# A change to a kernel

A Trainium2 kernel in raw Bass. Each change is traced through the code before it is run; then its result is given, and at the end why.

## The inputs

From the reference program:

~~~python
kernel_name = 'mk_macaron_d1_jaxref_r8_df00b2'
~~~

The reference program's inputs, by name, type and shape:

~~~text
L0_attn_x: float32 [4, 512, 128]
L0_attn_Wq: float32 [128, 128]
L0_attn_Wk: float32 [128, 128]
L0_attn_Wv: float32 [128, 128]
L0_ffn_ln1_g: float32 [128]
L0_ffn_ln1_b: float32 [128]
L0_ffn_ln2_g: float32 [128]
L0_ffn_ln2_b: float32 [128]
L0_ffn_wq: float32 [128, 128]
L0_ffn_bq: float32 [128]
L0_ffn_wk: float32 [128, 128]
L0_ffn_bk: float32 [128]
L0_ffn_wv: float32 [128, 128]
L0_ffn_bv: float32 [128]
L0_ffn_wo: float32 [128, 128]
L0_ffn_bo: float32 [128]
L0_ffn_gate_w: float32 [128, 8]
L0_ffn_gate_b: float32 [8]
L0_ffn_w1: float32 [8, 128, 512]
L0_ffn_b1: float32 [8, 512]
L0_ffn_w2: float32 [8, 512, 128]
L0_ffn_b2: float32 [8, 128]
~~~

## The kernel

This version passes the check below. Parts that the changes do not touch are left out, as marked.

~~~python
from contextlib import ExitStack
import numpy as np
import concourse.bass as bass
from concourse import mybir
F32 = mybir.dt.float32
BF16 = mybir.dt.bfloat16
I32 = mybir.dt.int32
U32 = mybir.dt.uint32
ALU = mybir.AluOpType
ACT = mybir.ActivationFunctionType
AX = mybir.AxisListType
P = 128
B, T = 4, 512
TT = T // P
NT = B * TT
NH, HD = 16, 8
E, F = 8, 512
FC = F // P
EPS = 1e-5
GROUP = 4
GROUPS = NH // GROUP
PARTS = 3
Q_PART = (0, 0, 0, 1, 1, 2)
K_PART = (0, 1, 2, 0, 1, 0)
RUNS = ((0, 3), (3, 2), (5, 1))
STACK = len(Q_PART) * HD
HALF = P // 2
PAIRS = GROUP // 2
# ... lines 29 to 33 left out
VW = HD + 1
# ... lines 35 to 37 left out
STORED = 2 * len(RUNS) * 16
_AT, _W = {}, 0
for _name, _n in (("ident", P), ("wq", P), ("wk", P), ("wv", P), ("wo", P), ("aq", P), ("ak", P), ("av", P),
                  ("bv", P), ("bo", P), ("causal", P), ("before", P), ("ones", P), ("gate_w", E), ("gate_b", E),
                  ("g1", 1), ("b1", 1), ("g2", 1), ("b2", 1), ("bq", 1), ("bk", 1), ("iota", E),
                  ("row", 1), ("dump", COLS), ("base", E),
                  ("upto", E * E), ("tops", E), ("tile", COLS), ("starts", COLS * E)):
    _AT[_name] = (_W, _W + _n)
# ... lines 46 to 52 stand in the diff
CLEAR = BLOCKS * ROW // 12
ROUTED = ((0, 12), (12, NT))
EW = F + FC * P + FC + P
NEXT = {(2, 2): 0, (3, 2): 1, (4, 2): 2}
# ... lines 57 to 62 stand in the diff
    return 16 * (layer * uses(j % DEEP) + j // DEEP + 1)
class Tally:
    def __init__(self, sem):
        self.sem, self.n = sem, 0
    def add(self, ins, by=1):
        ins.then_inc(self.sem, by)
        self.n += by
        return ins
# ... lines 71 to 118 left out
def program(nc, x, params, experts, out):
    with ExitStack() as ctx:
        def sb(name, shape, dt=F32):
            return ctx.enter_context(nc.sbuf_tensor(name, shape, dt))
# ... lines 123 to 129 left out
        X = sb("X", [P, NT, P])
        U = sb("U", [P, NT, P])
        N = sb("N", [P, NT, ROW])
        Nb = sb("Nb", [P, 2, TT, P])
        Y = sb("Y", [P, NT, P])
        stats = sb("stats", [P, NT, 6])
        mv = sb("mv", [P, NT, 2])
        rstd = sb("rstd", [P, NT, 1])
        nhalf = sb("nhalf", [P, NT])
        shift = sb("shift", [P, NT])
        twice = sb("twice", [P, NT, 1])
        hT = sb("hT", [P, 2, T])
        rest = sb("rest", [P, 2, 2, T])
        parts = sb("parts", [P, 2, 2, PARTS, T], BF16)
        Vall = sb("Vall", [P, B, TT * NH * VW])
        Qs = [sb(f"Qs{i}", [P, NH // 2, T], BF16) for i in range(2)]
        Ks = [sb(f"Ks{i}", [P, NH // 2, T], BF16) for i in range(2)]
# ... lines 147 to 156 left out
        tmp = sb("tmp", [P, TT, P])
        yt = sb("yt", [P, DEEP, P])
        xt = sb("xt", [P, DEEP, ROW])
# ... lines 160 to 165 stand in the diff
        gateW = sb("gateW", [P, E])
        gateC = sb("gateC", [P, 1, E])
# ... lines 168 to 190 left out
        W = [flat[:, i * EW:(i + 1) * EW] for i in range(DEEP)]
        AT_p = [flat[:, i * TT * T:(i + 1) * TT * T].rearrange("p (c t) -> p c t", t=T) for i in range(2)]
        AT_pT, AT_q, AT_k = ([flat[:, i * T:(i + 1) * T] for i in (a, a + 1)] for a in (8, 10, 12))
# ... lines 194 to 198 left out
        PS = ctx.enter_context(nc.psum_tensor("PS", [P, 8, T], F32))
        def pr(name, rows=P):
            a, b = _AT[name]
            return par[0:rows, a:b]
        S = {n: sem(n) for n in (
            "x_loaded0", "x_loaded1", "x_loaded2", "x_loaded3", "loaded", "x_stored",
            "v_ones", "ones_ready", "k_ones", "setup_done", "dve_step", "pool_step",
            "stat_done", "rstd_ready", "rows_ready", "hT_filled", "hT_ready", "qkv_filled", "v_read",
            "firsts_ready", "rests_ready", "mids_ready", "q_parts", "k_parts", "parts_stored0", "parts_stored1",
            "qk_loaded0", "qk_loaded1", "qk_loaded2", "qk_loaded3", "qk_loaded4", "qk_loaded5", "qk_loaded6", "qk_loaded7",
# ... lines 209 to 216 left out
        def link(eng, tally, ins):
            tally.add(ins)
            eng.wait_ge(tally.sem, tally.now())
# ... lines 220 to 227 left out
        def _(sp):
# ... lines 229 to 236 left out
            for i in range(2):
                for r in range(2):
                    sp.dma_start(Ks[i][r * HALF + STACK:r * HALF + STACK + PARTS, :, :],
                                 onesb[0:PARTS, :].unsqueeze(1).to_broadcast([PARTS, NH // 2, T])).then_inc(S["k_ones"], 16)
# ... lines 241 to 246 left out
            def load_max(layer, g):
                b, m0 = g // GROUPS, g % GROUPS * PAIRS
                sp.wait_ge(S["maxT_ready"], layer * LAYER_GROUPS + g + 1)
                for r in range(2):
                    rows = r * HALF + STACK
# ... lines 252 to 261 left out
            for layer in range(2):
                for b in range(B):
                    n = layer * B + b
                    for part in range(PARTS):
                        for j, dst in ((0, q_dram), (1, k_dram)):
                            if part < 2:
                                sp.wait_ge(S[("firsts_ready", "mids_ready")[part]], 2 * n + 1 + j)
                            else:
                                sp.wait_ge(S[("q_parts", "k_parts")[j]], n + 1)
# ... lines 271 to 274 left out
                            sp.dma_start(to, src).then_inc(S[f"parts_stored{b % 2}"], 16)
                    if b == 0:
                        sp.wait_ge(S["parts_stored0"], STORED * (2 * layer + 1))
                    load_stacks(layer, b)
                for i in range(2):
                    sp.wait_ge(S[f"parts_stored{i}"], STORED * 2 * (layer + 1))
# ... lines 281 to 310 left out
            for b in range(B):
                sp.wait_ge(S["ffn_done"], B + b + 1)
                sp.dma_start(out[b * T:(b + 1) * T, :].rearrange("(t p) d -> p t d", p=P),
                             X[:, b * TT:(b + 1) * TT, :]).then_inc(S["x_stored"], 16)
            sp.wait_ge(S["x_stored"], 16 * B)
        @block.gpsimd
        def _(pool):
# ... lines 318 to 325 left out
            def inverse_deviations(layer, rows, b):
                t = slice(b * TT, (b + 1) * TT)
                pool.wait_ge(S["stat_done"], stat_number(layer, rows, b))
                link(pool, step, nc.gpsimd.tensor_scalar(rstd[:, t, 0], mv[:, t, 1], EPS, 1.0, ALU.add, ALU.mult))
                nc.gpsimd.tensor_tensor(rstd[:, t, 0], rstd[:, t, 0], nhalf[:, t], ALU.pow).then_inc(S["rstd_ready"], 1)
            def twice_normal(layer, b):
                t = slice(b * TT, (b + 1) * TT)
                pool.wait_ge(S["stat_done"], stat_number(layer, "x", b))
                step.add(nc.gpsimd.tensor_scalar(shift[:, t], mv[:, t, 0], -1.0, None, ALU.mult))
                link(pool, step, nc.gpsimd.tensor_scalar(twice[:, t, 0], mv[:, t, 1], 1.0 + EPS, EPS * EPS, ALU.mult, ALU.add))
                link(pool, step, nc.gpsimd.tensor_tensor(twice[:, t, 0], twice[:, t, 0], nhalf[:, t], ALU.pow))
                nc.gpsimd.tensor_tensor(shift[:, t], shift[:, t], twice[:, t, 0], ALU.mult).then_inc(S["rstd_ready"], 1)
            def last_part(layer, b):
                n = layer * B + b
                pool.wait_ge(S["mids_ready"], 2 * n + 2)
                nc.gpsimd.tensor_tensor(parts[:, b % 2, 1, 2, :], rest[:, b % 2, 1, :], parts[:, b % 2, 1, 1, :],
                                        ALU.subtract).then_inc(S["k_parts"], 1)
            def split_max(layer, g):
                m = M[:, g % 2, :, :].rearrange("p c (r q) -> p (c r) q", q=PAIRS)
                part = Mp[:, g % 2, :, :, :, :].rearrange("p c r a q -> p (c r) a q")
                rest, none = (t[:, :, :].rearrange("p c (r q) -> p (c r) q", q=PAIRS) for t in (Mr, zero))
                pool.wait_ge(S["ring_read"], emptied(layer, ("max", (g + 1) * UNITS - 1, 1)))
                link(pool, step, nc.gpsimd.tensor_tensor(part[:, :, 0, :], m, none, ALU.add))
# ... lines 349 to 354 stand in the diff
                link(pool, step, nc.gpsimd.tensor_tensor(rstd[:, tiles, 0], rstd[:, tiles, 0], nhalf[:, tiles], ALU.pow))
                for t in range(b * TT, (b + 1) * TT):
                    step.add(nc.gpsimd.tensor_scalar(U[:, t, :], X[:, t, :], mv[:, t, 0:1], rstd[:, t, :], ALU.subtract, ALU.mult))
                pool.wait_ge(step.sem, step.now())
                rows = U[:, tiles, :]
                nc.gpsimd.tensor_tensor(rows, rows, pr("bo").unsqueeze(1).to_broadcast([P, TT, P]), ALU.add)\
# ... lines 361 to 368 left out
            for layer in range(2):
# ... lines 370 to 386 left out
                    nc.gpsimd.indirect_dma_start(y_dram, bass.IndirectOffsetOnAxis(tok_out[:, j:j + 1], 0),
                                                 yt[:, j % DEEP, :], None).then_inc(S[f"y_stored{j % DEEP}"], 16)
# ... lines 389 to 394 stand in the diff
            mm = nc.tensor.matmul
            pe.wait_ge(S["loaded"], 16)
# ... lines 397 to 422 stand in the diff
                        mm(PS[:, 7, 0:E], pr("ones"), gateW[:, :], start=True, stop=True)
                        mm(PS[:, 7, E:2 * E], xT[0][:, :], pr("gate_w"), start=True, stop=True).then_inc(S["gates_full"], 1)
            def stage_heads(layer):
                def free_bank(key):
# ... lines 427 to 434 left out
                    elif before[0] == "OT":
# ... lines 436 to 441 left out
                def maxima(e):
# ... lines 443 to 447 left out
                    for r in range(2):
                        rows = slice(r * HALF, r * HALF + STACK)
# ... lines 450 to 452 left out
                def max_columns(g):
                    s = free_bank(("mT", g))
                    pe.wait_ge(S["max_split"], layer * LAYER_GROUPS + g + 1)
                    bank = PS[0:PARTS * GROUP, s, :].bitcast(BF16)
# ... lines 457 to 460 left out
                def scores(e):
                    g, u = divmod(e, UNITS)
                    kc, p = divmod(u, PAIRS)
# ... lines 464 to 467 left out
                    for r in range(2):
                        rows = slice(r * HALF, r * HALF + STACK + PARTS)
# ... lines 470 to 472 left out
                def values(g, kc, half):
                    b, q = g // GROUPS, slice(half * (T // 2), (half + 1) * (T // 2))
                    if half == 0:
                        pe.wait_ge(S["exp_done"], layer * LAYER_UNITS + g * UNITS + PAIRS * (kc + 1) + 2)
# ... lines 477 to 522 left out
                def ranks(part):
# ... lines 524 to 528 left out
                    for t in range(t0):
                        mm(full, allb[:, :], hot[:, t:t + 1, :].to_broadcast([P, n, E]), start=False, stop=False)
                    pe.wait_ge(S["hot_ready"], layer * 2 + part + 1)
                    for t in range(t0, t0 + n - 1):
                        k = t - t0 + 1
                        mm(PS[:, s, k * E:n * E], allb[:, :], hot[:, t:t + 1, :].to_broadcast([P, n - k, E]), start=False, stop=False)
                    mm(PS[:, s, 0:(t1 - t0) * E], beforeb[:, :], hot[:, t0:t1, :].rearrange("p t e -> p (t e)"),
# ... lines 536 to 538 left out
                else:
                    pe.wait_ge(S["a_v_read"], B)
                    pe.wait_ge(S["a_o_read"], B)
                for e in range(LEAD):
                    maxima(e)
# ... lines 544 to 550 stand in the diff
                        max_columns(0)
                if layer == 0:
                    pe.wait_ge(S["k_ones"], 64)
                pe.wait_ge(S["rests_ready"], 2 * B * (layer + 1))
                pe.wait_ge(S["v_read"], B * (layer + 1))
# ... lines 556 to 598 left out
            def stage_experts(layer):
                done = layer * TILES
                def turn(j):
                    i = j % DEEP
                    pe.wait_ge(S[f"xt_loaded{i}"], filled_by(layer, j))
                    nc.tensor.transpose(PS[:, j % 2, 0:P], xt[:, i, 0:P], ident).then_inc(S["xt_full"], 1)
# ... lines 605 to 630 left out
            def stage_attention():
                def front(b, c):
                    hb = hT[:, b % 2, :]
                    if c == 0:
                        pe.wait_ge(S["a_rows"], b + 1)
# ... lines 636 to 639 left out
                        last.then_inc(S["a_hT_filled"], 1)
                    elif c == 1:
# ... lines 642 to 644 left out
                        mm(PS[:, 1, :], pr("aq"), hb, start=True, stop=True).then_inc(S["a_qkv_full"], 1)
                    elif c == 2:
                        mm(PS[:, 0, :], pr("ak"), hb, start=True, stop=True).then_inc(S["a_qkv_full"], 1)
                    else:
                        pe.wait_ge(S["a_qk_read"], 2 * b + 1)
                        for t in range(TT):
                            last = mm(PS[:, 1, t * P:(t + 1) * P], hb[:, t * P:(t + 1) * P], pr("av"), start=True, stop=True)
                        last.then_inc(S["a_qkv_full"], 1)
                def scores(b, c):
                    w, n = (c + 1) * P, b * TT + c
                    if c == 0:
# ... lines 656 to 663 stand in the diff
                    else:
                        pe.wait_ge(S["a_pT_read"], (TT - 1) * b + c + 1)
                def turn(b, c):
                    pe.wait_ge(S["a_exp"], b * TT + c + 1)
                    if b * TT + c >= 2:
                        turned_read((b * TT + c - 2) // TT, (c - 2) % TT)
                    for kc in range(c + 1):
                        last = nc.tensor.transpose(PS[:, 5 + c % 2, kc * P:(kc + 1) * P], AT_p[b % 2][:, c, kc * P:(kc + 1) * P], ident)
                    last.then_inc(S["a_pT_full"], 1)
                def sums(b, c):
                    turned_read(b, c)
# ... lines 675 to 683 stand in the diff
                for c in range(TT):
                    front(0, c)
                for s in range(B + 1):
                    for c in range(TT):
# ... lines 688 to 692 left out
                            front(s + 1, c)
                        if s and c:
# ... lines 695 to 700 stand in the diff
                stage_heads(layer)
                stage_experts(layer)
# ... lines 703 to 705 left out
        def _(act):
            activation = nc.scalar.activation
# ... lines 708 to 747 stand in the diff
                    activation(MT[:, g % 2, :], PS[0:PARTS * GROUP, ring_bank(("mT", g)), :].bitcast(BF16)[:, 0:T],
                               ACT.Copy).then_inc(S["maxT_ready"], 1)
                def take_heads(g):
                    act.wait_ge(S["pv_done"], 2 + (layer * LAYER_GROUPS + g + 1) * TT)
                    activation(oS[:, g % 2, :], PS[:, 6, :], ACT.Copy).then_inc(S["o_read"], 1)
                def outputs_T(b):
                    act.wait_ge(S["ring_full"], filled(layer, ("OT", b)))
                    activation(OT[:, :], PS[:, ring_bank(("OT", b)), :], ACT.Copy).then_inc(S["OT_ready"], 1)
                turned_max(0)
                for e in range(LAYER_UNITS):
# ... lines 758 to 761 left out
                    activation(Pb[:, u, :, :], PS[:, 2 + 2 * (u % 2):4 + 2 * (u % 2), :], ACT.Exp,
                               scale=float(HD) ** -0.5).then_inc(S["exp_done"], 1)
# ... lines 764 to 777 left out
                activation(hT2[:, B - 1, :], PS[:, ring_bank(("uT", B - 1)), :], ACT.Copy).then_inc(S["hT2_ready"], 1)
            def stage_experts(layer):
                for j in range(TILES):
                    act.wait_ge(S["mid_full"], layer * TILES + j + 1)
                    for c in range(FC):
                        last = activation(mid[j % 2][:, c, :], PS[:, 2 + j % 2, c * P:(c + 1) * P], ACT.Relu,
                                          bias=W[j % DEEP][:, 2 * F + c:2 * F + c + 1])
                    last.then_inc(S["mid_ready"], 1)
            def stage_attention():
                def front(b, c):
                    if c == 0:
                        act.wait_ge(S["a_hT_filled"], b + 1)
                        activation(hT[:, b % 2, :], PS[:, 0, :], ACT.Copy).then_inc(S["a_hT_ready"], 1)
                        return
                    act.wait_ge(S["a_qkv_full"], b * 3 + c)
                    if c == 1:
                        activation(AT_q[b % 2], PS[:, 1, :], ACT.Copy, scale=float(P) ** -0.5).then_inc(S["a_qk_read"], 1)
                    elif c == 2:
                        activation(AT_k[b % 2], PS[:, 0, :], ACT.Copy).then_inc(S["a_qk_read"], 1)
                    else:
                        activation(N[:, b * TT:(b + 1) * TT, 0:P], PS[:, 1, :].rearrange("p (t d) -> p t d", d=P), ACT.Copy).then_inc(S["a_v_read"], 1)
                for c in range(TT):
                    front(0, c)
                for s in range(B + 1):
                    for c in range(TT):
                        if s < B:
                            w = (c + 1) * P
                            act.wait_ge(S["a_max"], s * TT + c + 1)
                            activation(AT_p[s % 2][:, c, 0:w], PS[:, 3 + c % 2, 0:w], ACT.Exp, bias=amx[:, s % 2, c:c + 1],
                                       accum_out=asum[:, s, c:c + 1]).then_inc(S["a_exp"], 1)
                        if s and c == TT - 1:
                            act.wait_ge(S["a_pT_full"], (s - 1) * TT + c + 1)
# ... lines 810 to 815 stand in the diff
                stage_experts(layer)
                if layer == 0:
                    stage_attention()
        @block.vector
        def _(dve):
# ... lines 821 to 824 left out
            v.memset(Vall[:, :, :].rearrange("p b (c w) -> p (b c) w", w=VW)[:, :, HD:VW], 1.0).then_inc(S["v_ones"], 1)
            def setup():
                dve.wait_ge(S["loaded"], 16)
                link(dve, step, v.tensor_copy(identb[:, :], pr("ident")))
                v.tensor_scalar(gateW[:, :], pr("gate_w"), pr("g2"), None, ALU.mult)
# ... lines 830 to 835 stand in the diff
                for name, n in (("pv_done", 2), ("exp_done", 2), ("y_ready", 2), ("setup_done", 1)):
                    dve.sem_inc(S[name], n)
            def statistics(layer, rows, b, src):
                for t in range(b * TT, (b + 1) * TT):
                    step.add(v.bn_stats(stats[:, t, :], src[:, t, :]))
                dve.wait_ge(step.sem, step.now())
                for t in range(b * TT, (b + 1) * TT):
                    last = v.bn_aggr(mv[:, t, :], stats[:, t, :])
                last.then_inc(S["stat_done"], 1)
            def normalise(layer, rows, b, dst, src):
                dve.wait_ge(S["rstd_ready"], stat_number(layer, rows, b))
                for c in range(TT):
                    t = b * TT + c
                    last = v.tensor_scalar(dst[:, c, :], src[:, t, :], mv[:, t, 0:1], rstd[:, t, :], ALU.subtract, ALU.mult)
                return last
            def prep_statistics(layer, b):
# ... lines 852 to 874 stand in the diff
                    if layer == 0 and b == 1:
                        setup()
# ... lines 877 to 889 stand in the diff
                    for r in range(2):
                        j = r * PAIRS + p
                        dve.wait_ge(S["ring_full"], filled(layer, ("max", e, r)))
                        v.tensor_reduce(M[:, g % 2, c, j:j + 1], PS[:, ring_bank(("max", e, r)), :], AX.X, ALU.max, negate=True)\
                            .then_inc(S["ring_read"], 1)
                def normalise_heads(g):
                    dve.wait_ge(S["ring_full"], filled(layer, ("oT", g)))
                    bank = PS[:, ring_bank(("oT", g)), :].rearrange("p (c j w) -> p c j w", c=TT, j=GROUP)
                    if g:
                        dve.wait_ge(S["ring_read"], emptied(layer, ("oT", g - 1)))
                    link(dve, step, v.reciprocal(rden[:, :, :, :], bank[:, :, :, HD:HD + 1]))
                    h0 = (g % GROUPS) * GROUP * HD
                    v.tensor_tensor(O[:, :, h0:h0 + GROUP * HD].rearrange("p c (j d) -> p c j d", d=HD),
                                    bank[:, :, :, 0:HD], rden[:, :, :, :].to_broadcast([P, TT, GROUP, HD]),
                                    ALU.mult).then_inc(S["ring_read"], 1)
                def project(b):
# ... lines 906 to 908 left out
                    v.tensor_tensor(Ub, PS[:, ring_bank(("wo", b)), :], Ub, ALU.add).then_inc(S["ring_read"], 1)
# ... lines 910 to 912 left out
                def rows(b):
                    normalise(layer, "ffn", b, N[:, b * TT:(b + 1) * TT, 0:P], U).then_inc(S["n_ready"], 1)
                def means(part):
                    t0, t1 = ROUTED[part]
                    each = [P, t1 - t0, E]
                    dve.wait_ge(S["stat_done"], stat_number(layer, "ffn", t1 // TT - 1))
                    link(dve, step, v.tensor_tensor(L2[:, t0:t1, :], mv[:, t0:t1, 0:1].to_broadcast(each), gateC[:, :, :].to_broadcast(each), ALU.mult))
                def choose(part):
# ... lines 921 to 924 left out
                    bank = PS[:, ring_bank(("lg", part)), 0:(t1 - t0) * E].rearrange("p (t e) -> p t e", e=E)
                    dve.wait_ge(S["ring_full"], filled(layer, ("lg", part)))
                    dve.wait_ge(S["rstd_ready"], stat_number(layer, "ffn", t1 // TT - 1))
                    v.tensor_tensor(Lp, bank, L2p, ALU.subtract).then_inc(S["ring_read"], 1)
# ... lines 929 to 935 left out
                    v.tensor_tensor(hot[:, t0:t1, :], io, mxp.to_broadcast(each), ALU.is_equal).then_inc(S["hot_ready"], 1)
# ... lines 937 to 946 left out
                def tile_table():
# ... lines 948 to 955 left out
                    step.add(v.tensor_reduce(ends[:, :], lowers[:, :, :], AX.X, ALU.add))
                    link(dve, step, v.tensor_tensor(skip[:, :], pr("tops"), nt[:, :], ALU.subtract))
                    link(dve, step, v.tensor_tensor(passed[:, :, :], pr("starts").rearrange("p (j e) -> p j e", e=E),
                                                    ends[:, :].unsqueeze(1).to_broadcast(spread), ALU.is_ge))
                    link(dve, step, v.tensor_tensor(jumps[:, :, :], passed[:, :, :], skip[:, :].unsqueeze(1).to_broadcast(spread), ALU.mult))
                    link(dve, step, v.tensor_reduce(blockf[:, :], jumps[:, :, :], AX.X, ALU.add))
                    v.tensor_tensor(blocki[:, :], blockf[:, :], pr("tile"), ALU.add).then_inc(S["blocks_ready"], 1)
                    step.add(v.tensor_tensor(blockf[:, :], blockf[:, :], pr("tile"), ALU.add))
                    link(dve, step, v.tensor_tensor(step_up[:, :], limit[:, 1:E + 1], limit[:, 0:E], ALU.subtract))
                    link(dve, step, v.tensor_tensor(jumps[:, :, :], passed[:, :, :], step_up[:, :].unsqueeze(1).to_broadcast(spread), ALU.mult))
                    link(dve, step, v.tensor_reduce(lastf[:, :], jumps[:, :, :], AX.X, ALU.add))
                    link(dve, step, v.scalar_tensor_tensor(lastf[:, :], blockf[:, :], float(P), lastf[:, :], ALU.mult, ALU.subtract))
                    link(dve, step, v.tensor_scalar(lastf[:, :], lastf[:, :], pr("row"), limit[:, 0:1], ALU.add, ALU.subtract))
                    link(dve, step, v.scalar_tensor_tensor(dump[:, :], lastf[:, :], 0.0, pr("dump"), ALU.is_ge, ALU.mult))
# ... lines 970 to 980 stand in the diff
                        row_max(e + LEAD)
                    if u == HEADS_AT and g:
# ... lines 983 to 991 left out
                    if e == ROWS_AT[-1]:
                        means(0)
                        rows(0)
# ... lines 995 to 1009 left out
            def stage_experts(layer):
# ... lines 1011 to 1014 left out
                def turned(j):
                    dve.wait_ge(S["xt_full"], done + j + 1)
                    step.add(v.tensor_tensor(tok_out[:, j:j + 1], xt[:, j % DEEP, P:P + 1], dump[:, j:j + 1], ALU.max))
                    v.tensor_scalar(xT[j % 2][:, :], PS[:, j % 2, 0:P], pr("g2"), pr("b2"), ALU.mult, ALU.add).then_inc(S["xT_ready"], 1)
                def result(j):
# ... lines 1020 to 1023 left out
                    v.tensor_tensor(yt[:, i, :], PS[:, 4 + j % 2, 0:P], W[i][:, 2 * F + FC:EW], ALU.add).then_inc(S["y_ready"], 1)
                turned(0)
                turned(1)
                for j in range(TILES):
                    if j + 2 < TILES:
                        turned(j + 2)
                    result(j)
            def add_half(dst, src):
                return v.scalar_tensor_tensor(dst.rearrange("p t d -> p (t d)"), src.rearrange("p t d -> p (t d)"), 0.5,
                                              dst.rearrange("p t d -> p (t d)"), ALU.mult, ALU.add)
            def finish_ffn(layer, b):
                dve.wait_ge(S[f"y_loaded{b}"], 16 * (layer + 1))
                t = slice(b * TT, (b + 1) * TT)
                add_half(X[:, t, :], Y[:, t, :]).then_inc(S["ffn_done"], 1)
            def stage_attention():
                def updated(b):
# ... lines 1040 to 1054 stand in the diff
                    dve.wait_ge(S["a_pT_full"], b * TT + c + 1)
                    v.tensor_copy(AT_pT[c % 2][:, 0:w], PS[:, 5 + c % 2, 0:w]).then_inc(S["a_pT_read"], 1)
                def add_up(b):
# ... lines 1058 to 1073 stand in the diff
                            maxima(s, c)
                        if s and c < TT - 1:
                            turned(s - 1, c)
                        if c == 1 and s >= 2:
# ... lines 1078 to 1085 stand in the diff
                stage_experts(layer)
                if layer == 0:
# ... lines 1088 to 1090 left out
def kernel(**inputs):
# ... lines 1092 to 1095 left out
    for n in ("wq", "wk", "wv", "wo", "gate_w"):
# ... lines 1097 to 1134 left out
~~~

## The check

Each version is built for the chip and then run in the instruction-level simulator with its race detector on. The run must end, and the outputs must be finite and agree with the reference within bounds. A version can fail by a data race, a semaphore race, a deadlock, NaN or inf, wrong values, a read of memory that it has not written, or a refusal by the build. The simulator fills memory that was never written with NaN and refuses most reads of bytes that still belong to an earlier tile. The race detector takes semaphore waits and drains, with what follows from them, as order. Queue order serves between TensorE's matmuls and transposes, except in the row-tile case below; on another engine it does not order a compute instruction's write after an earlier compute instruction's read, whatever the distance. It also counts as data races, when nothing orders them, two engines on one PSUM bank and 32-partition quadrant, reads included; two matmuls from different row tiles of one tiling mode into one bank and quadrant; and two Pool instructions in which different Q7 cores both read or both write the same 16 partitions, the cores being counted from each operand's start partition. A wait on an engine's compute instruction covers its earlier compute instructions. Most reads of SBUF or PSUM bytes last written under another tensor's name are refused, padding included.

## Change 1, to the kernel above

~~~diff
--- before.py
+++ after.py
@@ -46,7 +46,9 @@
     _W += _n
 PARAMS = _W
 DEEP = 6
-SUMS = (2, 7)
+SUMS = (2, 7, 2, 2)
+THROUGH = 2
+APART, ALONE = (6, 3, 4, 5), (7, 7, 7, 7)
 ROW = P + 4
 REGION = NT
 BLOCKS = E * REGION + E - 1
@@ -57,6 +59,10 @@
 PREPARED = len(NEXT)
 def stat_number(layer, rows, b):
     return (layer * 3 + ("x", "ffn", "attn").index(rows)) * B + b + 1
+def prep_banks(layer, b):
+    if layer == 0:
+        return 2, 3, 4, 5
+    return ALONE if b < THROUGH else APART
 def uses(i):
     return len(range(i % DEEP, TILES, DEEP))
 def filled_by(layer, j):
@@ -160,6 +166,7 @@
         xT = [sb(f"xT{i}", [P, P]) for i in range(2)]
         mid = [sb(f"mid{i}", [P, FC, P]) for i in range(2)]
         identb = sb("identb", [P, P], BF16)
+        causalb = sb("causalb", [P, P], BF16)
         onesb = sb("onesb", [PARTS, T], BF16)
         beforeb = sb("beforeb", [P, P], BF16)
         allb = sb("allb", [P, P], BF16)
@@ -349,6 +356,14 @@
                 link(pool, step, nc.gpsimd.tensor_tensor(rest, m, part[:, :, 0, :], ALU.subtract))
                 link(pool, step, nc.gpsimd.tensor_tensor(part[:, :, 1, :], rest, none, ALU.add))
                 nc.gpsimd.tensor_tensor(part[:, :, 2, :], rest, part[:, :, 1, :], ALU.subtract).then_inc(S["max_split"], 1)
+            def attention_rows(b):
+                pool.wait_ge(S["rstd_ready"], stat_number(0, "attn", b))
+                if b >= 2:
+                    pool.wait_ge(S["a_hT_filled"], b - 1)
+                for c in range(TT):
+                    t = b * TT + c
+                    last = nc.gpsimd.tensor_scalar(Nb[:, b % 2, c, :], X[:, t, :], mv[:, t, 0:1], rstd[:, t, :], ALU.subtract, ALU.mult)
+                last.then_inc(S["a_rows"], 1)
             def residual_rows(layer, b):
                 tiles = slice(b * TT, (b + 1) * TT)
                 link(pool, step, nc.gpsimd.tensor_scalar(rstd[:, tiles, 0], mv[:, tiles, 1], EPS, 1.0, ALU.add, ALU.mult))
@@ -389,6 +404,7 @@
                 if layer == 0:
                     for b in range(B):
                         inverse_deviations(layer, "attn", b)
+                        attention_rows(b)
         @block.tensor
         def _(pe):
             ident = pr("ident")
@@ -397,26 +413,39 @@
             pe.wait_ge(S["setup_done"], 1)
             def turn_rows(layer, b):
                 pe.wait_ge(S["rows_ready"], layer * B + b + 1)
-                for c in range(TT):
-                    last = nc.tensor.transpose(PS[:, 2, c * P:(c + 1) * P], Nb[:, b % 2, c, :], ident)
-                last.then_inc(S["hT_filled"], 1)
-            def project_qk(layer, b):
-                n = layer * B + b
-                pe.wait_ge(S["hT_ready"], n + 1)
-                if b:
-                    pe.wait_ge(S["rests_ready"], 2 * n)
-                for j, w in enumerate(("wq", "wk")):
-                    mm(PS[:, 3 + j, :], pr(w), hT[:, b % 2, :], start=True, stop=True).then_inc(S["qkv_filled"], 1)
-            def project_v(layer, b):
-                if b:
+                if layer and 0 < b < THROUGH:
                     pe.wait_ge(S["v_read"], layer * B + b)
                 for c in range(TT):
-                    last = mm(PS[:, 5, c * P:(c + 1) * P], hT[:, b % 2, c * P:(c + 1) * P], pr("wv"), start=True, stop=True)
+                    last = nc.tensor.transpose(PS[:, prep_banks(layer, b)[0], c * P:(c + 1) * P], Nb[:, b % 2, c, :], ident)
+                last.then_inc(S["hT_filled"], 1)
+            def project_in(layer, b, j):
+                n = layer * B + b
+                if j == 0:
+                    pe.wait_ge(S["hT_ready"], n + 1)
+                if layer and b < THROUGH:
+                    pe.wait_ge(S["rests_ready"], 2 * n + j)
+                elif n and j == 0:
+                    pe.wait_ge(S["rests_ready"], 2 * n)
+                mm(PS[:, prep_banks(layer, b)[1 + j], :], pr(("wq", "wk")[j]), hT[:, b % 2, :], start=True, stop=True)\
+                    .then_inc(S["qkv_filled"], 1)
+            def project_v(layer, b):
+                n = layer * B + b
+                if layer and b < THROUGH:
+                    pe.wait_ge(S["rests_ready"], 2 * n + 2)
+                elif n:
+                    pe.wait_ge(S["v_read"], n)
+                for c in range(TT):
+                    last = mm(PS[:, prep_banks(layer, b)[3], c * P:(c + 1) * P], hT[:, b % 2, c * P:(c + 1) * P], pr("wv"),
+                              start=True, stop=True)
                 last.then_inc(S["qkv_filled"], 1)
             def stage_prep(layer):
-                for b in range(B - 1):
+                if layer:
+                    pe.wait_ge(S["a_exp"], B * TT)
+                    project_v(layer, 1)
+                for b in range(2 * layer, B - 1):
                     turn_rows(layer, b)
-                    project_qk(layer, b)
+                    project_in(layer, b, 0)
+                    project_in(layer, b, 1)
                     project_v(layer, b)
                     if layer == 0 and b == 0:
                         pe.wait_ge(S["gates_ready"], 1)
@@ -544,7 +573,8 @@
                     if e == 1:
                         turn_rows(layer, B - 1)
                     if e == 2:
-                        project_qk(layer, B - 1)
+                        project_in(layer, B - 1, 0)
+                        project_in(layer, B - 1, 1)
                     if e == 3:
                         project_v(layer, B - 1)
                     if e == UNITS + 2:
@@ -656,8 +686,10 @@
                         pe.wait_ge(S["a_qk_read"], 2 * (b + 1))
                     if n >= 2:
                         pe.wait_ge(S["a_exp"], n - 1)
-                    mm(PS[:, 3 + c % 2, 0:w], AT_q[b % 2][:, c * P:w], AT_k[b % 2][:, 0:w],
-                       start=True, stop=True).then_inc(S["a_s_full"], 1)
+                    mm(PS[:, 3 + c % 2, 0:w], AT_q[b % 2][:, c * P:w], AT_k[b % 2][:, 0:w], start=True, stop=False,
+                       skip_group_check=True)
+                    mm(PS[:, 3 + c % 2, w - P:w], identb[:, :], causalb[:, :], start=False, stop=True,
+                       skip_group_check=True).then_inc(S["a_s_full"], 1)
                 def turned_read(b, c):
                     if c == TT - 1:
                         pe.wait_ge(S["a_pT3_read"], b + 1)
@@ -675,9 +707,9 @@
                     if c == 0:
                         pe.wait_ge(S["a_v_read"], b + 1)
                         if b >= 2:
-                            pe.wait_ge(S["a_o_read"], b - 1)
+                            pe.wait_ge(S["a_o_read"], (0, 0, 1, 3)[b])
                     for kc in range(c + 1):
-                        last = mm(PS[:, SUMS[b % 2], c * P:(c + 1) * P], AT_pT[c % 2][:, kc * P:(kc + 1) * P],
+                        last = mm(PS[:, SUMS[b], c * P:(c + 1) * P], AT_pT[c % 2][:, kc * P:(kc + 1) * P],
                                   N[:, b * TT + kc, 0:P], start=(kc == 0), stop=(kc == c))
                     if c == TT - 1:
                         last.then_inc(S["a_o_full"], 1)
@@ -695,6 +727,20 @@
                             sums(s - 1, c - 1)
                         elif s >= 2:
                             sums(s - 2, TT - 1)
+                        if (s, c) == (3, 1):
+                            turn_rows(1, 0)
+                        if (s, c) == (3, 2):
+                            project_in(1, 0, 0)
+                        if (s, c) == (3, 3):
+                            project_in(1, 0, 1)
+                        if (s, c) == (4, 0):
+                            project_v(1, 0)
+                        if (s, c) == (4, 1):
+                            turn_rows(1, 1)
+                        if (s, c) == (4, 2):
+                            project_in(1, 1, 0)
+                        if (s, c) == (4, 3):
+                            project_in(1, 1, 1)
                 sums(B - 1, TT - 1)
             for layer in range(2):
                 stage_prep(layer)
@@ -708,40 +754,53 @@
             act.wait_ge(S["loaded"], 16)
             activation(amx[:, 0, 0:1], pr("row"), ACT.Exp, scale=-1.0)
             act.wait_ge(S["setup_done"], 1)
+            def rows(layer, b):
+                act.wait_ge(S["rstd_ready"], stat_number(layer, "x", b))
+                if b >= 2:
+                    act.wait_ge(S["hT_filled"], layer * B + b - 1)
+                elif layer:
+                    act.wait_ge(S["a_hT_filled"], B)
+                for c in range(TT):
+                    t = b * TT + c
+                    last = activation(Nb[:, b % 2, c, :], X[:, t, :], ACT.Identity, bias=shift[:, t:t + 1], scale=twice[:, t, :])
+                last.then_inc(S["rows_ready"], 1)
+            def turned(layer, b):
+                act.wait_ge(S["hT_filled"], layer * B + b + 1)
+                activation(hT[:, b % 2, :], PS[:, prep_banks(layer, b)[0], :], ACT.Identity, bias=pr("b1"), scale=pr("g1"))\
+                    .then_inc(S["hT_ready"], 1)
+            def firsts(layer, b, j):
+                n = layer * B + b
+                if n >= 2 and j == 0:
+                    act.wait_ge(S[f"parts_stored{b % 2}"], n // 2 * STORED)
+                act.wait_ge(S["qkv_filled"], 3 * n + 1 + j)
+                activation(parts[:, b % 2, j, 0, :], PS[:, prep_banks(layer, b)[1 + j], :], ACT.Identity, bias=pr(("bq", "bk")[j]))\
+                    .then_inc(S["firsts_ready"], 1)
+            def mids(layer, b):
+                for j in range(2):
+                    act.wait_ge(S["rests_ready"], 2 * (layer * B + b) + j + 1)
+                    activation(parts[:, b % 2, j, 1, :], rest[:, b % 2, j, :], ACT.Copy).then_inc(S["mids_ready"], 1)
             def stage_prep(layer):
-                def rows(b):
-                    act.wait_ge(S["rstd_ready"], stat_number(layer, "x", b))
-                    if b >= 2:
-                        act.wait_ge(S["hT_filled"], layer * B + b - 1)
-                    for c in range(TT):
-                        t = b * TT + c
-                        last = activation(Nb[:, b % 2, c, :], X[:, t, :], ACT.Identity, bias=shift[:, t:t + 1], scale=twice[:, t, :])
-                    last.then_inc(S["rows_ready"], 1)
-                def turned(b):
-                    act.wait_ge(S["hT_filled"], layer * B + b + 1)
-                    activation(hT[:, b % 2, :], PS[:, 2, :], ACT.Identity, bias=pr("b1"), scale=pr("g1")).then_inc(S["hT_ready"], 1)
-                def firsts(b):
-                    n = layer * B + b
-                    if n >= 2:
-                        act.wait_ge(S[f"parts_stored{b % 2}"], n // 2 * STORED)
-                    for j, bias in ((0, "bq"), (1, "bk")):
-                        act.wait_ge(S["qkv_filled"], 3 * n + 1 + j)
-                        activation(parts[:, b % 2, j, 0, :], PS[:, 3 + j, :], ACT.Identity, bias=pr(bias)).then_inc(S["firsts_ready"], 1)
-                def mids(b):
-                    for j in range(2):
-                        act.wait_ge(S["rests_ready"], 2 * (layer * B + b) + j + 1)
-                        activation(parts[:, b % 2, j, 1, :], rest[:, b % 2, j, :], ACT.Copy).then_inc(S["mids_ready"], 1)
-                rows(0)
-                turned(0)
-                rows(1)
-                firsts(0)
-                for b in range(1, B):
-                    turned(b)
-                    mids(b - 1)
-                    if b < B - 1:
-                        rows(b + 1)
-                    firsts(b)
-                mids(B - 1)
+                if layer == 0:
+                    rows(0, 0)
+                    turned(0, 0)
+                    rows(0, 1)
+                    firsts(0, 0, 0)
+                    firsts(0, 0, 1)
+                    turned(0, 1)
+                    mids(0, 0)
+                    rows(0, 2)
+                    firsts(0, 1, 0)
+                    firsts(0, 1, 1)
+                turned(layer, 2)
+                mids(layer, 1)
+                rows(layer, 3)
+                firsts(layer, 2, 0)
+                firsts(layer, 2, 1)
+                turned(layer, 3)
+                mids(layer, 2)
+                firsts(layer, 3, 0)
+                firsts(layer, 3, 1)
+                mids(layer, 3)
             def stage_heads(layer):
                 def turned_max(g):
                     act.wait_ge(S["ring_full"], filled(layer, ("mT", g)))
@@ -810,6 +869,24 @@
                             activation(AT_pT[c % 2], PS[:, 5 + c % 2, :], ACT.Copy).then_inc(S["a_pT3_read"], 1)
                         if s < B - 1:
                             front(s + 1, c)
+                        if (s, c) == (2, 3):
+                            rows(1, 0)
+                        if (s, c) == (3, 1):
+                            turned(1, 0)
+                        if (s, c) == (3, 2):
+                            firsts(1, 0, 0)
+                            rows(1, 1)
+                        if (s, c) == (3, 3):
+                            firsts(1, 0, 1)
+                        if (s, c) == (4, 0):
+                            mids(1, 0)
+                        if (s, c) == (4, 1):
+                            turned(1, 1)
+                            rows(1, 2)
+                        if (s, c) == (4, 2):
+                            firsts(1, 1, 0)
+                        if (s, c) == (4, 3):
+                            firsts(1, 1, 1)
             for layer in range(2):
                 stage_prep(layer)
                 stage_heads(layer)
@@ -830,6 +907,7 @@
                 link(dve, step, v.tensor_scalar(xT[0][:, :], pr("ones"), pr("b2"), None, ALU.mult))
                 dve.sem_inc(S["gates_ready"], 1)
                 v.tensor_copy(beforeb[:, :], pr("before"))
+                step.add(v.tensor_copy(causalb[:, :], pr("causal")))
                 v.memset(allb[:, :], 1.0)
                 step.add(v.memset(limit[:, E:E + 1], 0.0))
                 link(dve, step, v.tensor_copy(hot[:, NT, :], pr("base")))
@@ -852,23 +930,28 @@
                 if layer == 0:
                     dve.wait_ge(S[f"x_loaded{b}"], 16)
                 statistics(layer, "x", b, X)
+            def rests(layer, b, j):
+                n = layer * B + b
+                dve.wait_ge(S["firsts_ready"], 2 * n + j + 1)
+                v.scalar_tensor_tensor(rest[:, b % 2, j, :], PS[:, prep_banks(layer, b)[1 + j], :], pr(("bq", "bk")[j]),
+                                       parts[:, b % 2, j, 0, :], ALU.add, ALU.subtract).then_inc(S["rests_ready"], 1)
+            def take_values(layer, b):
+                n = layer * B + b
+                dve.wait_ge(S["qkv_filled"], 3 * n + 3)
+                Vb = Vall[:, b, :].rearrange("p (c h w) -> p c h w", h=NH, w=VW)
+                v.tensor_tensor(Vb[:, :, :, 0:HD], PS[:, prep_banks(layer, b)[3], :].rearrange("p (c h d) -> p c h d", c=TT, d=HD),
+                                pr("bv").rearrange("p (h d) -> p h d", d=HD).unsqueeze(1).to_broadcast([P, TT, NH, HD]),
+                                ALU.add).then_inc(S["v_read"], 1)
+            def thirds(layer, b):
+                n = layer * B + b
+                dve.wait_ge(S["mids_ready"], 2 * n + 1)
+                v.tensor_tensor(parts[:, b % 2, 0, 2, :], rest[:, b % 2, 0, :], parts[:, b % 2, 0, 1, :],
+                                ALU.subtract).then_inc(S["q_parts"], 1)
+            def prepare(layer, b):
+                rests(layer, b, 0)
+                rests(layer, b, 1)
+                take_values(layer, b)
             def stage_heads(layer):
-                def rests(b):
-                    n = layer * B + b
-                    for j, bias in ((0, "bq"), (1, "bk")):
-                        dve.wait_ge(S["firsts_ready"], 2 * n + j + 1)
-                        v.scalar_tensor_tensor(rest[:, b % 2, j, :], PS[:, 3 + j, :], pr(bias), parts[:, b % 2, j, 0, :],
-                                               ALU.add, ALU.subtract).then_inc(S["rests_ready"], 1)
-                    dve.wait_ge(S["qkv_filled"], 3 * n + 3)
-                    Vb = Vall[:, b, :].rearrange("p (c h w) -> p c h w", h=NH, w=VW)
-                    v.tensor_tensor(Vb[:, :, :, 0:HD], PS[:, 5, :].rearrange("p (c h d) -> p c h d", c=TT, d=HD),
-                                    pr("bv").rearrange("p (h d) -> p h d", d=HD).unsqueeze(1).to_broadcast([P, TT, NH, HD]),
-                                    ALU.add).then_inc(S["v_read"], 1)
-                def thirds(b):
-                    n = layer * B + b
-                    dve.wait_ge(S["mids_ready"], 2 * n + 1)
-                    v.tensor_tensor(parts[:, b % 2, 0, 2, :], rest[:, b % 2, 0, :], parts[:, b % 2, 0, 1, :],
-                                    ALU.subtract).then_inc(S["q_parts"], 1)
                 for b in range(B):
                     if layer == 0 or b >= PREPARED:
                         prep_statistics(layer, b)
@@ -877,13 +960,14 @@
                 if layer == 0:
                     dve.wait_ge(S["v_ones"], 1)
                 for b in range(2):
-                    rests(b)
-                    thirds(b)
+                    if layer == 0 or b >= 1:
+                        prepare(layer, b)
+                        thirds(layer, b)
                     if layer == 0 and b == 1:
                         dve.wait_ge(S["gates_full"], 1)
                         v.tensor_copy(gateC[:, 0, :], PS[:, 7, 0:E])
                         v.tensor_tensor(gateB[:, 0, :], PS[:, 7, E:2 * E], pr("gate_b"), ALU.add).then_inc(S["gates_read"], 1)
-                rests(2)
+                prepare(layer, 2)
                 def row_max(e):
                     g, u = divmod(e, UNITS)
                     p, c = divmod(u, TT)
@@ -970,11 +1054,11 @@
                 for e in range(LEAD):
                     row_max(e)
                     if e == 1:
-                        thirds(2)
+                        thirds(layer, 2)
                     if e == 2:
-                        rests(3)
+                        prepare(layer, 3)
                     if e == 3:
-                        thirds(3)
+                        thirds(layer, 3)
                 for e in range(LAYER_UNITS):
                     g, u = divmod(e, UNITS)
                     if e + LEAD < LAYER_UNITS:
@@ -1040,15 +1124,10 @@
                     finish_ffn(0, b)
                     dve.wait_ge(S["ffn_done"], b + 1)
                     statistics(0, "attn", b, X)
-                def rows(b):
-                    if b >= 2:
-                        dve.wait_ge(S["a_hT_filled"], b - 1)
-                    normalise(0, "attn", b, Nb[:, b % 2, :, :], X).then_inc(S["a_rows"], 1)
                 def maxima(b, c):
                     w = (c + 1) * P
                     dve.wait_ge(S["a_s_full"], b * TT + c + 1)
                     bank = PS[:, 3 + c % 2, :]
-                    link(dve, step, v.tensor_tensor(bank[:, w - P:w], bank[:, w - P:w], pr("causal"), ALU.add))
                     v.tensor_reduce(amx[:, b % 2, c:c + 1], bank[:, 0:w], AX.X, ALU.max, negate=True).then_inc(S["a_max"], 1)
                 def turned(b, c):
                     w = (c + 1) * P
@@ -1058,16 +1137,12 @@
                     dve.wait_ge(S["a_o_full"], b + 1)
                     t = slice(b * TT, (b + 1) * TT)
                     link(dve, step, v.reciprocal(arec[:, :, 0], asum[:, b, :]))
-                    v.tensor_tensor(tmp[:, :, :], PS[:, SUMS[b % 2], :].rearrange("p (c d) -> p c d", d=P),
+                    v.tensor_tensor(tmp[:, :, :], PS[:, SUMS[b], :].rearrange("p (c d) -> p c d", d=P),
                                     arec[:, :, :].to_broadcast([P, TT, P]), ALU.mult).then_inc(S["a_o_read"], 1)
                     dve.wait_ge(S["a_o_read"], b + 1)
                     link(dve, step, v.tensor_tensor(X[:, t, :], X[:, t, :], tmp[:, :, :], ALU.add))
-                updated(0)
-                updated(1)
-                rows(0)
-                updated(2)
-                rows(1)
-                updated(3)
+                for b in range(B):
+                    updated(b)
                 for s in range(B + 1):
                     for c in range(TT):
                         if s < B:
@@ -1078,8 +1153,13 @@
                             add_up(s - 2)
                         if (s, c) in NEXT:
                             prep_statistics(1, NEXT[s, c])
-                    if s < 2:
-                        rows(s + 2)
+                        if (s, c) == (3, 2):
+                            rests(1, 0, 0)
+                        if (s, c) == (3, 3):
+                            rests(1, 0, 1)
+                        if (s, c) == (4, 0):
+                            take_values(1, 0)
+                            thirds(1, 0)
                 add_up(B - 1)
             for layer in range(2):
                 stage_heads(layer)
~~~

### Trace

1. The hunks in order.
- `SUMS` becomes (2, 7, 2, 2). `prep_banks` gives 2,3,4,5 in layer 0, bank 7 for everything in layer 1 batches 0 and 1, and (6,3,4,5) for layer 1 batches 2 and 3.
- `causalb`, a bf16 SBUF tensor, is added.
- The Pool engine gets `attention_rows`, which writes `Nb` and increments `a_rows`.
- TensorE: `turn_rows`, `project_in` and `project_v` take their banks from `prep_banks`. Layer 1's `stage_prep` starts at batch 2, with a leading `project_v(1, 1)`.
- TensorE attention: the scores bank gets a second, accumulating matmul for the mask. The `a_o_read` wait becomes `(0, 0, 1, 3)[b]`. Layer 1 preparation is inserted at (3,1) to (4,3).
- ScalarE: `rows`, `turned`, `firsts` and `mids` move out and are also called at (2,3) to (4,3).
- VectorE: the `causalb` copy is added, `rests`, `take_values` and `thirds` are split out, the mask add in `maxima` is removed, `rows` is removed, and layer 1 batch 0 work is inserted at (3,2) to (4,0).

2. Mask matmul. The first matmul has `start=True, stop=False` on columns 0:w. The second has `start=False` on w-P:w, inside columns whose bits the first has just set, so it adds. The product `identb.T @ causalb` is the mask. Both matmuls share all four quadrants and one engine, in order. `maxima` waits `a_s_full`, incremented on the second matmul. The `causalb` copy is followed on the same engine by `link(dve, step, v.tensor_copy(hot...))`, whose wait covers earlier instructions, and attention comes much later. The mask's magnitude is not printed, and nothing points to a rounding fault.

3. Pool rows. `attention_rows(b)` waits `rstd_ready` for its own batch, incremented by the preceding pow. For b=2 it waits `a_hT_filled` >= 1, so transposes of batch 0 have left `Nb[:, 0]`; for b=3 it waits for 2. Operands are SBUF only, and each Q7 core keeps its own partitions. `a_rows` rises once per batch, as `front` expects.

4. Does `SUMS[2] == SUMS[3] == 2` hang or overwrite? For batch 2, `a_o_read` >= 1 means batch 0's sums have been read from bank 2. For batch 3 the wait of 3 stands in `sums(3, 0)` at (4,1). The third increment is `add_up(2)` on VectorE at (4,1), which needs `a_o_full` >= 3 from `sums(2, 3)`, issued by TensorE at (4,0). Before it VectorE runs `turned(3, 1)`, which needs `turn(3, 1)`. The call lines 688 to 692 are left out; with `turn` ahead of `sums` in a trip this drains. No cycle appears.

5. Bank 7's users in attention: batch 1's sums, then layer 1's preparation. Writers: `sums(1, 0..2)` at s=2, c=1..3, and `sums(1, 3)` at (3,0), which increments `a_o_full` to 2. Reader: `add_up(1)` on VectorE at s=3, c=1, reading `PS[:, SUMS[b], :]` with b=1, bank 7, and only then incrementing `a_o_read` to 2.
New writer: `if (s, c) == (3, 1): turn_rows(1, 0)`, which transposes into `prep_banks(1, 0)[0]` = 7. Is that write ordered after the read?

6. The waits inside `turn_rows(1, 0)`: `rows_ready` >= 5; the `v_read` wait is skipped because `0 < b` is false. The fifth `rows_ready` is ScalarE's `rows(1, 0)`, placed at (2,3). It waits `rstd_ready` >= stat_number(1, "x", 0) = 13 and `a_hT_filled` >= 4. Statistics 13 come from `prep_statistics(1, 0)` at VectorE (2,2), after `add_up(0)` at (2,1) but before VectorE's s=3. `a_hT_filled` 4 comes from `front(3, 0)` at s=2. The printed `twice_normal(1, 0)` waits only for statistics 13. None of this includes `add_up(1)`.

7. TensorE's other waits up to that point:
- `scores(3, 1)`, n=13, waits `a_exp` >= 12, the exp of (2,3), which rests on VectorE's maximum at (2,3).
- `turn(2, 1)` waits `a_exp` >= 10 and, through `turned_read(1, 3)`, `a_pT3_read` >= 2, a ScalarE copy at (2,3).
- `sums(2, 0)` waits `a_pT_read` >= 3*2+0+1 = 7, the copy `turned(2, 0)` at VectorE (3,0). It was preceded by `a_o_read` >= 1 and `a_v_read` >= 3.
All these VectorE instructions precede `add_up(1)`. The first `a_pT_read` count issued behind `add_up(1)` is `turned(2, 2)` at (3,2), awaited by `sums(2, 2)` at (3,3). The `a_o_read` >= 3 wait is at (4,1). Both come after the transpose.

8. In time as well, `add_up(1)` stands behind `maxima(3, 1)` and `turned(2, 1)` on VectorE, and these depend on TensorE's (3,1) scores and turn. After those TensorE has only the small `sums(2, 0)` before the transposes, so the write can overtake the read. Per the Trainium skill's page on PSUM, TensorE writing a bank and quadrant while VectorE reads it is a collision, and engines are independent unless a semaphore joins them. Could lines 688 to 692 hold a wait? They are unseen, but five lines fit exactly `scores`, `turn` and the guard of `front`.

9. The rest of bank 7. `project_in(1, 0, 0)` waits `hT_ready` 5, so the transposes have been read. `project_in(1, 0, 1)` waits `rests_ready` >= 9, made by VectorE at (3,2). `project_v(1, 0)` waits 10, made at (3,3). `turn_rows(1, 1)` waits `v_read` >= 5, from `take_values(1, 0)` at (4,0). `project_v(1, 1)` waits 12, made in `stage_heads(1)`. These chains close. Banks 2 to 5 in layer 0 keep equivalent waits. Batch 2 of layer 1 uses bank 6, whose last attention reader, ScalarE's copy at (4, 3), is awaited by `turned_read(3, 3)` in `sums(3, 3)`.

10. Weighing: `add_up(1)`'s read of bank 7 and `turn_rows(1, 0)`'s write have no semaphore path between them in the printed code. The race detector goes by order, so it should report this however the timing falls; corrupted batch 1 values would be the secondary effect. Remaining doubt lies in the left-out lines. The forecast is a data race on PSUM bank 7 in attention step (3,1).

Verdict before the run: it fails with a data race (chance of passing: 8 in 100).

### Result

The version failed with a data race.

~~~text
PsumBankConflict: PSUM bank conflict (core 0): DVE READ(PS) and the earlier PE WRITE(PS) both use PSUM bank 7, partitions 0-31, and nothing orders them: the earlier instruction is PE instruction #1612 and engine DVE is only synchronized with PE instructions through #1607.
Prior Instruction I-4670 :  PE Matmult out=[dt.float32@PS_set+3968:[[4096, 128], [1, 128]]] in=[dt.float32@par_set:[[2015, 128], [1, 128]], dt.float32@Nb_set+384:[[1024, 128], [1, 128]]] start_tensor_calc=True stop_tensor_calc=True is_transpose=True tile_size=(128, 128) tile_position=(0, 0)  update:S[hT_filled]++1
Current Instruction I-9289 : DVE TensorTensor wait:S[dve_step]>=133 out=[dt.float32@tmp_set:[[512, 128], [1, 512]]] in=[dt.float32@PS_set+3584:[[4096, 128], [1, 512]], dt.float32@arec_set:[[4, 128], [1, 4], [0, 128]]] op=AluOpType.mult  update:S[a_o_read]++1
~~~

## Trying a fix

Steps 5 to 8 found it: PE #1612 (I-4670, PS+3968) is the last transpose of `turn_rows(1, 0)`, I-9289 is `add_up(1)`. The repair needs `a_o_read` >= 2 there. Also, `project_in(1, 1, 1)` waits for `rests_ready` 11, made after `add_up(3)`, before `sums(3, 3)`: it must follow.

~~~diff
--- before.py
+++ after.py
@@ -729,4 +729,5 @@
                             sums(s - 2, TT - 1)
                         if (s, c) == (3, 1):
+                            pe.wait_ge(S["a_o_read"], 2)
                             turn_rows(1, 0)
                         if (s, c) == (3, 2):
@@ -740,7 +741,6 @@
                         if (s, c) == (4, 2):
                             project_in(1, 1, 0)
-                        if (s, c) == (4, 3):
-                            project_in(1, 1, 1)
                 sums(B - 1, TT - 1)
+                project_in(1, 1, 1)
             for layer in range(2):
                 stage_prep(layer)
~~~

`add_up(1)` needs only scores, turns and sums issued before the new wait, so it drains. With `sums(3, 3)` first, `add_up(3)` finishes, `stage_heads(1)` runs `rests(1, 1, 0)`, and `rests_ready` reaches 11. ScalarE's `firsts(1, 1, 1)` stands behind its last `a_pT3_read`, so it cannot block the sums. `qkv_filled` keeps its order. What remains open is an ordering or mask fault that the first report hid, in lines left out; a pass is more likely. Chance of passing: 82 in 100.

The patched version passed the check.

The pass confirms that the two edits together are enough; the patched version was not run on a chip. No run had the new wait without the move, so the deadlock rests on the printed code. The patch cures the race, and puts `project_in(1, 1, 1)` behind the last sums. "it must follow" is too strong: `rests(1, 1, 0)` could move from `stage_heads(1)` to VectorE's (4, 3), behind `firsts(1, 1, 0)`.

## Why change 1 failed

By the PSUM page of the Trainium skill, two engines on one bank and quadrant must be ordered. Before the change, preparation used banks 2 to 5, away from the bank 7 sums. A chip can collide, or lose the sums before they are read (not run). For the second fault: an engine must not wait for a count whose maker needs that engine's later work.

The trace in hindsight. The forecast was right. Steps 5 to 7 decided it: bank 7's reader, the new writer, and a walk through the TensorE waits up to (3, 1). The numbers recount correctly: statistics 13, `a_exp` 12 and 10, `a_pT3_read` 2, `a_pT_read` 7.

Step 9 is false where it says that the chains close: it skips `project_in(1, 1, 1)` at (4, 3). VectorE makes the eleventh `rests_ready` in `stage_heads(1)`, behind `add_up(3)`, which waits `a_o_full` >= 4 from `sums(3, 3)`, and the failing version issues that after (4, 3). By the printed code this is a deadlock, which the first run did not report because the race stopped it. The pass of the patched version agrees with this but does not prove it.

Step 7 also has a small slip: in `sums` the `a_pT_read` wait comes first, and the `a_v_read` and `a_o_read` waits follow it. Step 8 guessed that the left-out lines hold no further wait, and step 4 guessed their call order. The message settles the first doubt, since nothing orders the pair. Step 4's finding of no cycle at the `a_o_read` wait of 3 fits the pass, in which that wait is unchanged.

To carry over. When work from a later stage is moved into a loop that still uses its PSUM bank, find the bank's last read on each engine and check that, for each, some wait before the new write needs a count raised by that read or by a later compute instruction or drain of its engine. Waits for the new work's own inputs may all stop short of it. Check also that every count the moved work waits for can be raised without its maker needing anything that the waiting engine issues later.
